# A change to a kernel

A Trainium2 kernel in raw Bass. Each change is traced through the code before it is run; then its result is given, and at the end why.

## The inputs

From the reference program:

~~~python
kernel_name = 'mk_gnn_resnorm_d2_gnn_r8_5178b4'
~~~

The reference program's inputs, by name, type and shape:

~~~text
x: float32 [1250, 768]
src: int32 [21250]
dst: int32 [21250]
L0_gnn_W: float32 [64, 64]
L0_gnn_attn_l: float32 [1, 12, 64]
L0_gnn_attn_r: float32 [1, 12, 64]
L0_gnn_W_res: float32 [64, 64]
L1_gnn_W1: float32 [768, 1024]
L1_gnn_a_src1: float32 [4, 256]
L1_gnn_a_dst1: float32 [4, 256]
L1_gnn_b1: float32 [1024]
L1_gnn_g1: float32 [1024]
L1_gnn_be1: float32 [1024]
L1_gnn_Wr1: float32 [768, 1024]
L1_gnn_br1: float32 [1024]
L1_gnn_W2: float32 [1024, 768]
L1_gnn_a_src2: float32 [1, 768]
L1_gnn_a_dst2: float32 [1, 768]
L1_gnn_b2: float32 [768]
L1_gnn_g2: float32 [768]
L1_gnn_be2: float32 [768]
L1_gnn_Wr2: float32 [1024, 768]
L1_gnn_br2: float32 [768]
~~~

## The kernel

This version passes the check below. Parts that the changes do not touch are left out, as marked.

~~~python
from contextlib import ExitStack
import concourse.bass as bass
from concourse import mybir
F32 = mybir.dt.float32
BF16 = mybir.dt.bfloat16
F16 = mybir.dt.float16
I32 = mybir.dt.int32
U16 = mybir.dt.uint16
ALU = mybir.AluOpType
ACT = mybir.ActivationFunctionType
AX = mybir.AxisListType.X
P = 128
BANK = 512
NO_EDGE_FACTOR = 1.0e29
MAX_FLOOR = -1.0e29
SLOPE = 0.2
LN_EPS = 1e-5
LN_TINY = 2.0 ** -60
class Counter:
    def __init__(self, handle):
        self.handle = handle
        self.value = 0
    def now(self):
        return self, self.value
class Queue:
    def __init__(self):
        self.steps = []
        self.reached = {}
    def after(self, *events):
        for event in events:
            if event is None:
                continue
            counter, value = event
            if self.reached.get(counter, 0) < value:
                self.reached[counter] = value
                self.steps.append(lambda e, c=counter, v=value: e.wait_ge(c.handle, v))
        return self
    def run(self, step, counter=None, by=1):
        if counter is None:
            self.steps.append(step)
            return None
        counter.value += by
        self.steps.append(lambda e: step(e).then_inc(counter.handle, by))
        return counter.now()
    def play(self, engine):
        for step in self.steps:
            step(engine)
def gnn_kernel(nc, x, src, dst, W0, attn_l, attn_r, Wres, W1, a_src1, a_dst1, b1, g1, be1, Wr1, br1,
               W2, a_src2, a_dst2, b2, g2, be2, Wr2, br2, out):
    N, D = x.shape
    E = src.shape[0]
    C0 = W0.shape[0]
    H0 = D // C0
    H1, C1 = a_src1.shape
    HC = H1 * C1
    NT = (N + P - 1) // P
    KT = D // P
    KH = HC // P
    EP = 125
    ET = E // EP
    assert EP * ET == E and ET % 2 == 0 and 2 * C0 == P and HC == 2 * BANK
    rows = [min(P, N - i * P) for i in range(NT)]
    pieces = [(c, min(BANK, N - c)) for c in range(0, N, BANK)]
    pair_units = [range(i, i + 2) for i in range(0, NT, 2)]
    units = [range(0, 4), range(4, 7), range(7, 10)]
    RING = 8
    GT = 5
    GROUPS = ET // GT
    WIN = 64
    assert GROUPS * GT == ET and GROUPS % 2 == 0 and NT % 2 == 0 and (NT // 2) * WIN <= BANK
    x1_dram = nc.dram_tensor("x1_spill", (N, D), F32, kind="Internal").ap()
    base_dram = nc.dram_tensor("base_spill", (N, D), F32, kind="Internal").ap()
    with ExitStack() as ctx:
        def sbuf(name, free, dt=F32, parts=P):
            return ctx.enter_context(nc.sbuf_tensor(name, [parts] + list(free), dt))
        def counter(name):
            return Counter(ctx.enter_context(nc.semaphore(name)))
        LC = sbuf("LC", [NT, N])
        LC2 = LC[:, :, :].rearrange("p a b -> p (a b)")
        R1 = sbuf("R1", [10240])
        R2 = sbuf("R2", [10240])
        R3 = sbuf("R3", [2 * NT * D])
        rowbuf = sbuf("rowbuf", [2, N])
# ... lines 84 to 97 left out
        psum = ctx.enter_context(nc.psum_tensor("psum", [P, 8, BANK], F32))
        banks = [psum[:, b, :] for b in range(8)]
        turn_banks, misc_banks, acc_banks = banks[0:2], banks[2:4], banks[4:8]
        def view(region, start, shape, dt=F32, parts=P):
            n = 1
            for s in shape:
                n *= s
            words = n if dt == F32 or dt == I32 else n // 2
            ap = region[0:parts, start:start + words]
            if dt != F32:
                ap = ap.bitcast(dt)
            if len(shape) == 2:
                ap = ap.rearrange("p (a b) -> p a b", a=shape[0])
            if len(shape) == 3:
                ap = ap.rearrange("p (a b c) -> p a b c", a=shape[0], b=shape[1])
            return ap
        CT = view(R1, 0, [NT, N], U16)
# ... lines 115 to 117 left out
        def edge_view(shape, dt=F32, parts=P):
            ap = view(LC2, edge_at[0], shape, dt, parts)
            n = 1
            for size in shape:
                n *= size
            edge_at[0] += n if dt in (F32, I32) else (n + 1) // 2
            assert edge_at[0] <= NT * N
            return ap
        HOT = GT
# ... lines 127 to 164 left out
        def load(name, dst_ap, src_ap, *waits):
            c = counter("dma_" + name)
            sync.after(*waits)
            return sync.run(lambda e: e.dma_start(dst_ap, src_ap), c, 16)
        def rows_in(name, tile_ap, dram, *waits):
            full = (NT - 1) * P
            a = load(name + "_full", tile_ap[:, 0:NT - 1, :],
                     dram[0:full, :].rearrange("(t p) d -> p t d", p=P), *waits)
            b = load(name + "_last", tile_ap[0:rows[-1], NT - 1, :], dram[full:N, :])
            return a, b
        def spread(vec, parts=P):
            return vec.partition_broadcast(parts)
# ... lines 177 to 190 left out
        ev = pool.run(lambda e: e.memset(zeros, 0.0), c_const)
# ... lines 192 to 202 left out
        c_dve = counter("dve_done")
        c_act = counter("act_done")
        c_pe = counter("pe_done")
# ... lines 206 to 214 left out
        ev = dve.run(lambda e: e.tensor_reduce(group_ends[:, 1:2], groups_f, AX, ALU.max), c_dve)
        dve.after(ev)
        ev = dve.run(lambda e: e.tensor_scalar(group_ends[:, 0:1], group_ends[:, 0:1], float(N - WIN), None, ALU.min),
                     c_dve)
# ... lines 219 to 229 left out
        ev = pe.run(lambda e: e.matmul(banks[4][0:EP, 0:GROUPS], group_ends[:, 0:1].to_broadcast([GROUPS, EP]),
                                       ident[0:GROUPS, 0:GROUPS], start=True, stop=True), c_pe)
        dve.after(ev)
        dve.run(lambda e: e.tensor_copy(base_i[:, 0:GROUPS], banks[2][0:1, 0:GROUPS]), c_dve)
        ev = dve.run(lambda e: e.tensor_reduce(widest, banks[2][0:1, P:P + GROUPS], AX, ALU.max), c_dve)
# ... lines 235 to 238 left out
        ev = dve.run(lambda e: e.tensor_copy(base_all, banks[4][0:EP, 0:GROUPS]), c_dve)
# ... lines 240 to 251 left out
        def load_span(e):
            e.wait_ge(c_dve.handle, ev_span[1])
            span[e.engine] = e.value_load(base_i[0:1, GROUPS:GROUPS + 1], min_val=0, max_val=N)
        def windows_dve(e):
            def tile(t, j, again):
                if again:
                    e.wait_ge(c_win_free.handle, t + (1 - HOT))
                e.tensor_scalar(hot_full[j], iota_h[0:EP, :], src_f[:, bass.ds(t, 1)], None, ALU.is_equal)
                e.tensor_scalar(hot_part[j][:, 0:WIN], iota_h[0:EP, 0:WIN], dst_rel[:, bass.ds(t, 1)],
                                None, ALU.is_equal).then_inc(c_win_hot.handle, 1)
            def add(g, half):
                e.wait_ge(c_win_sum.handle, g + 1)
                base = e.value_load(base_i[0:1, bass.ds(g, 1)], min_val=0, max_val=N - WIN)
                window = CT[:, :, bass.ds(base, WIN)].rearrange("p (b i) w -> p b i w", b=2)
                e.wait_ge(c_win_added.handle, g)
                e.tensor_tensor(window, window, psum_window(half), ALU.add).then_inc(c_win_added.handle, 1)
            def group(g, half):
                for j in range(GT):
                    tile(g * GT + j, j, True)
                    if j == GT // 2:
                        add(g + (-1), 1 - half)
# ... lines 273 to 279 left out
        def psum_window(half):
            return psum[:, 4 * half:4 * half + 2, 0:(NT // 2) * WIN].rearrange("p b (i w) -> p b i w", w=WIN)
        def all_dve(e):
            for g in range(NT // 2):
# ... lines 284 to 296 left out
                e.wait_ge(c_all_hot.handle, (g + 1) * ET)
                e.tensor_scalar(src_f, src_f, float(-2 * P), None, ALU.add).then_inc(c_all_kept.handle, 1)
                e.wait_ge(c_all_kept.handle, 2 * g + 2)
        def dve_counts(e):
            load_span(e)
            with e.If(span[e.engine] < WIN):
                windows_dve(e)
            with e.Else():
                all_dve(e)
        dve.after(ev_rel, ev_CT0)
        dve.steps.append(dve_counts)
        dve.steps.append(lambda e: e.drain().then_inc(c_counted.handle, 1))
        c_counted.value = 1
        ev_counted = c_counted.now()
# ... lines 311 to 329 left out
        def all_pe(e):
            def product(buf, g, start, stop):
                last = None
                for a in range(2):
                    k = 2 * g + a
                    for (c, w), bank in zip(pieces, all_sum[a]):
                        if buf is None:
                            last = e.matmul(bank[0:rows[k], 0:w], zeros[:, 0:rows[k]], zeros[:, 0:w],
                                            start=start, stop=stop)
                        else:
                            last = e.matmul(bank[0:rows[k], 0:w], hot_part[buf][:, a * P:a * P + rows[k]],
                                            hot_full[buf][:, c:c + w], start=False, stop=False)
                return last
            for g in range(NT // 2):
# ... lines 344 to 346 left out
                with e.Fori(0, ET // 2) as r:
                    for buf in range(2):
                        e.wait_ge(c_all_hot.handle, r * 2 + (g * ET + buf + 1))
                        product(buf, g, False, False).then_inc(c_all_free.handle, 1)
                product(None, g, False, True).then_inc(c_all_sum.handle, 1)
        def pe_begin(e):
            load_span(e)
            e.sem_inc(c_all_free.handle, 2)
        def pe_segment(e, n):
            with e.If(span[e.engine] < WIN):
                windows_pe(e, 2 * n)
                windows_pe(e, 2 * n + 1)
            if n == GROUPS // 2 - 1:
                with e.Else():
                    all_pe(e)
# ... lines 362 to 364 left out
        def count_segment():
            n = segments[0]
            if n < GROUPS // 2:
                segments[0] += 1
                pe.steps.append(lambda e: pe_segment(e, n))
        for _ in range(3):
# ... lines 371 to 373 left out
        def side_bank():
            side[0] ^= 1
            return (3, 7)[side[0]]
# ... lines 377 to 381 left out
        ev = pe.run(lambda e: e.transpose(banks[b_w][:, 2 * P:2 * P + C0], Wres_twice.rearrange("p a b -> p (a b)"),
                                          ident[0:C0, 0:C0]), c_pe)
# ... lines 384 to 396 left out
        ev = pe.run(lambda e: e.matmul(banks[b2_][:, 0:2 * H0], W0_twice.rearrange("p a b -> p (a b)"), attnT,
                                       start=True, stop=True), c_pe)
        act.after(ev)
        for half in range(2):
# ... lines 401 to 444 left out
        def mask_tile(k, ev_ln):
            m = rows[k]
            dve.after(ev_ln)
            dve.run(lambda e: e.scalar_tensor_tensor(
                out=LC[0:m, k, :], in0=LC[0:m, k, :], scalar=NO_EDGE_FACTOR, in1=LC[0:m, k, :], op0=ALU.mult,
                op1=ALU.min), c_dve)
            dve.after(ev_diag)
            return dve.run(lambda e: e.tensor_tensor_reduce(
                colbuf[0:m, 0, 0:m], CT[0:m, k, k * P:k * P + m], ident[0:m, 0:m], 1.0, 0.0, ALU.mult, ALU.add,
                diag_count[0:m, k:k + 1]), c_dve)
# ... lines 455 to 479 left out
        ring_free = [None] * RING
        ring_at = [0]
# ... lines 482 to 484 left out
        acc_free = [count_free[1]] * 4
# ... lines 486 to 500 left out
        def edge_maximum(i, row_ap, row_ev, slot, junk):
            m = rows[i]
            dve.after(row_ev, junk_written[0])
            junk_written[0] = dve.run(lambda e: e.tensor_tensor_reduce(
                junk[0:m, :], row_ap[0:m, :], LC[0:m, i, :], 1.0, MAX_FLOOR, ALU.add, ALU.max,
                row_max[0:m, slot:slot + 1]), c_dve)
        def unit_maxima(tiles, slot, dst_col, net):
            n = len(tiles)
            t = row_max[:, slot:slot + net.together * n].rearrange("p (h t) -> p h t", t=n)
            def terms(ap):
                return ap[:, tiles[0]:tiles[-1] + 1, dst_col:dst_col + net.together].rearrange("p t h -> p h t")
            dve.after(junk_written[0])
            ev = dve.run(lambda e: e.tensor_tensor(t, t, terms(att), ALU.add), c_dve)
            dve.after(ev)
            ev = dve.run(lambda e: e.scalar_tensor_tensor(out=t, in0=t, scalar=SLOPE, in1=t, op0=ALU.mult,
                                                          op1=ALU.max), c_dve)
            dve.after(ev)
            return dve.run(lambda e: e.tensor_tensor(t, t, terms(net.att_slope), ALU.subtract), c_dve)
        def relu_row(i, row_ap, row_ev, dst_col, slot, net):
            m = rows[i]
            act.after(row_ev, ring_free[slot])
            return act.run(lambda e: e.activation(ring[0:m, slot, :], row_ap[0:m, :], ACT.Relu,
                                                  bias=net.att_rest[0:m, i, dst_col:dst_col + 1],
                                                  scale=1.0 - SLOPE), c_act)
        def score_row(i, slot, relu_ev, max_slot, max_ev):
            m = rows[i]
            dve.after(relu_ev, max_ev)
            return dve.run(lambda e: e.scalar_tensor_tensor(
                out=ring[0:m, slot, :], in0=ring[0:m, slot, :], scalar=row_max[0:m, max_slot:max_slot + 1],
                in1=LC[0:m, i, :], op0=ALU.subtract, op1=ALU.add), c_dve)
        def columns(s, unit_rows, slots, col_ap, free_evs, bias_of):
            m = rows[s]
            b = turn_at[0] % 2
            turn_at[0] += 1
            pe.after(turn_free[b])
            w = 0
            stretch = {}
            for (slot, ev_s), (h, i) in zip(slots, unit_rows):
                pe.after(ev_s)
                n = rows[i]
                ev = pe.run(lambda e, slot=slot, n=n, w=w: e.transpose(
                    turn_banks[b][0:m, w:w + n], ring[0:n, slot, s * P:s * P + m], ident[0:n, 0:n]), c_pe)
                stretch[h] = stretch.get(h, (w, w))[0], w + n
                w += n
            if s == NT - 1:
                for slot, _ in slots:
                    ring_free[slot] = ev
            act.after(ev, *free_evs)
            for h, (lo, hi) in stretch.items():
                turn_free[b] = act.run(lambda e, h=h, lo=lo, hi=hi: e.activation(
                    col_ap[0:m, lo:hi], turn_banks[b][0:m, lo:hi], ACT.Exp, bias=bias_of(h)), c_act)
            return turn_free[b], stretch
        class Net:
            def __init__(self, together, units, att_slope, att_rest, src_col, dst_col, row_bufs, junk, ring_slots,
                         two_first=False):
                self.together, self.units = together, units
                self.att_slope, self.att_rest, self.src_col, self.dst_col = att_slope, att_rest, src_col, dst_col
                self.row_bufs, self.junk, self.ring_slots = row_bufs, junk, ring_slots
                self.two_first = two_first
            def scale_terms(self, *evs):
                dve.after(*evs)
                n = self.att_slope.shape[2]
                dve.run(lambda e: e.tensor_scalar(self.att_slope, att[:, :, 0:n], SLOPE, None, ALU.mult), c_dve)
                return dve.run(lambda e: e.tensor_scalar(self.att_rest, att[:, :, 0:n], 1.0 - SLOPE, None,
                                                         ALU.mult), c_dve)
        junk_written = [None]
        row_ready = []
        max_free = [None, None]
        def attention(net, n_heads, begin_head, column, use, finish):
            G, U = net.together, len(net.units)
            todo = [(g, u) for g in range(n_heads // G) for u in range(U)]
            made = {}
            row_evs = {}
            row_readers = {}
            def row_buf(h):
                return net.row_bufs[h % len(net.row_bufs)]
            def make_row(h, piece):
                row_readers.setdefault(h, [])
                row_evs[h] = row_of(net.src_col(h), row_buf(h), piece, row_readers.get(h - len(net.row_bufs), []))
            def beside(old, s):
                g, u = old
                if (g + 1) * G >= n_heads:
                    return
                if u == 0 and (g or not net.two_first):
                    begin_head(g + 1, s)
                k = u - (U - 1 - G)
                if 0 <= k < G and s in (1, 4, 7):
                    make_row((g + 1) * G + k, s // 3)
            def rows_of(unit):
                g, u = unit
                return [(h, i) for h in range(g * G, (g + 1) * G) for i in net.units[u]]
            for n in range(len(todo) + 1):
# ... lines 593 to 595 left out
                if new:
# ... lines 597 to 606 left out
                    def maximum(j, h, i, half=half):
                        if j == 0:
                            dve.after(max_free[half // 4])
                        edge_maximum(i, row_buf(h), row_evs[h], half + j, net.junk)
                        row_readers[h].append(junk_written[0])
                    def all_maxima(g=g, u=u, half=half, state=state):
                        state["ev"] = unit_maxima(net.units[u], half, net.dst_col(g * G), net)
                    def relu(j, h, i, state=state):
                        slot = ring_at[0] % net.ring_slots
                        ring_at[0] += 1
                        state[j] = slot, relu_row(i, row_buf(h), row_evs[h], net.dst_col(h), slot, net)
                        row_readers[h].append(state[j][1])
                    def score(j, i, half=half, state=state, new=new):
                        slot, relu_ev = state[j]
                        made[new].append((slot, score_row(i, slot, relu_ev, half + j, state["ev"])))
                        max_free[half // 4] = made[new][-1][1]
                    new_rows = list(enumerate(rows_of(new)))
                    R = len(new_rows)
                    plan = {}
                    for j, (h, i) in new_rows:
                        plan.setdefault(j, []).append(lambda j=j, h=h, i=i: maximum(j, h, i))
                    plan[R - 1].append(all_maxima)
                    for j, (h, i) in new_rows:
                        plan.setdefault(2 * j - 0.5, []).append(lambda j=j, h=h, i=i: relu(j, h, i))
                        plan.setdefault(R + j, []).append(lambda j=j, i=i: score(j, i))
                if not old:
                    for n_at, at in enumerate(sorted(plan)):
                        for step in plan[at]:
                            step()
                        if net.two_first and n_at < NT:
                            begin_head(1, n_at)
                    column(new, 0, rows_of(new), made[new])
                    continue
                for s in range(NT):
                    for at in (s - 0.5, s):
                        for step in plan.get(at, []):
                            step()
                    beside(old, s)
                    if s + 1 < NT:
                        column(old, s + 1, rows_of(old), made[old])
                    elif new:
                        column(new, 0, rows_of(new), made[new])
                    use(old, s, net.units[old[1]])
                finish(old, net.units[old[1]])
        col_free0 = [()] * COLS0
        col_slot = {}
# ... lines 653 to 655 left out
        recip_read = [None]
        c_sum = counter("col_sums")
        for slot in range(RING):
            ring_free[slot] = turned_free[1]
        act.after(ev_LC)
        def unit_number0(unit):
            return unit[0] * len(pair_units) + unit[1]
        def column0(unit, s, unit_rows, slots):
            c = (unit_number0(unit) * NT + s) % COLS0
            col_slot[unit, s] = columns(s, unit_rows, slots, cols0[:, c, :], col_free0[c],
                                        lambda h: att_slope0[0:rows[s], s, h:h + 1])
# ... lines 667 to 746 left out
        ev_x0, x0_read, ev_x1, ev_spill = {}, {}, [], []
# ... lines 748 to 765 left out
        def load_x0(i):
            if i < NT:
                ev_x0[i] = load(f"x0_{i}", x0[0:rows[i], i % X0, :], x[i * P:i * P + rows[i], :], x0_read.get(i - X0),
                                ev_rhs)
        def first_sum(i):
            m = rows[i]
            tile = acc0[0:m, i, :]
            dve.after(acc0_done[0], ev_x0[i])
            ev = x0_read[i] = dve.run(lambda e: e.scalar_tensor_tensor(
                out=tile, in0=tile, scalar=0.0, in1=x0[0:m, i % X0, :], op0=ALU.max, op1=ALU.add), c_dve)
            load_x0(i + X0)
            norm_ready[i] = norm_stats(i, tile, D, [ev])
        def first_norm(i):
            m = rows[i]
            tile = acc0[0:m, i, :]
            dve.after(norm_ready[i])
            ev_x1.append(dve.run(lambda e: e.tensor_scalar(
                tile, tile, moments[0:m, i, 0:1], rstd[0:m, i:i + 1], ALU.subtract, ALU.mult), c_dve))
            ev_spill.append(load(f"x1_out_{i}", x1_dram[i * P:i * P + m, :], tile, ev_x1[-1]))
# ... lines 785 to 787 left out
        def load_first_weights():
            free = [ring_free[s] for s in range(2)]
            w1_ev[0] = [load("w1_0", W1_first, W1[:, 0:C1].rearrange("(k p) c -> p k c", p=P), *free),
                        load("a1s_0", a1_first[0], spread(a_src1[0])),
                        load("a1d_0", a1_first[1], spread(a_dst1[0]))]
        def begin0(g, i):
            pass
        net0 = Net(2, pair_units, att_slope0, view(R1, RING * N, [NT, 2 * H0]), lambda h: h, lambda h: H0 + h,
# ... lines 796 to 807 left out
        ev = act.run(lambda e: e.activation(diag_ln[:, 0:NT - 1], diag_count[:, 0:NT - 1], ACT.Ln, bias=2.0, scale=2.0), c_act)
        ev = act.run(lambda e: e.activation(diag_ln[0:rows[-1], NT - 1:NT], diag_count[0:rows[-1], NT - 1:NT],
                                            ACT.Ln, bias=2.0, scale=2.0), c_act)
# ... lines 811 to 819 left out
        def transpose_rows(src_ap, dst_ap, n_k, tile_evs, *free_evs):
            last = None
            for c, w in pieces:
                for k in range(n_k):
                    b = turn_at[0] % 2
                    turn_at[0] += 1
                    pe.after(turn_free[b])
                    for i in range(c // P, (c + w + P - 1) // P):
                        pe.after(tile_evs[i])
                        ev = pe.run(lambda e, b=b, c=c, i=i, k=k: e.transpose(
                            turn_banks[b][:, i * P - c:i * P - c + rows[i]],
                            src_ap[0:rows[i], i, k * P:(k + 1) * P], ident[0:rows[i], 0:rows[i]]), c_pe)
                    act.after(ev, *free_evs)
                    last = turn_free[b] = act.run(lambda e, b=b, c=c, w=w, k=k: e.copy(
                        dst_ap[:, k, c:c + w], turn_banks[b][:, 0:w]), c_act)
            return last
        ev_x1T = transpose_rows(acc0, x1T, KT, ev_x1, ev_attn0_pe, ev_attn0)
        XL = NT * (C1 + 1)
        base = NT * D
# ... lines 839 to 845 left out
        ring_junk = view(R1, (RING - 1) * N, [N])
# ... lines 847 to 852 left out
        xl_free = [None] * 4
# ... lines 854 to 857 left out
        def begin1(h, i):
# ... lines 859 to 894 left out
            row_ready[:] = [ev]
        def column1(unit, s, unit_rows, slots):
            c = col_at[0] % 3
            col_at[0] += 1
            ev, _ = columns(s, unit_rows, slots, colbuf[:, c, :], [col_free[c]],
                            lambda h: net1.att_slope[0:rows[s], s, 2 * h:2 * h + 1])
            col_slot[unit, s] = c, ev
# ... lines 902 to 917 left out
        def finish1(unit, tiles):
# ... lines 919 to 931 left out
            for j, i in enumerate(tiles):
                n = rows[i]
                acc_free[j] = dve.run(lambda e, j=j, n=n, i=i: e.scalar_tensor_tensor(
                    out=h_buf[0:n, i, h * C1:(h + 1) * C1], in0=acc_banks[j][0:n, 0:C1], scalar=recip[0:n, j:j + 1],
                    in1=b1_b[0:n, :], op0=ALU.mult, op1=ALU.add), c_dve)
            b1_free[0] = recip_read[0] = acc_free[len(tiles) - 1]
            if h == H1 - 1:
                for i in tiles:
                    h_norm[i] = norm_stats(i, h_buf[0:rows[i], i, :], HC, [recip_read[0]])
            if unit == (H1 - 1, len(units) - 2):
                load_residual_weights()
        last_slots = len(units[-1])
        ring_at[0] = (RING - 1 - last_slots - (H1 * NT - last_slots)) % (RING - 1)
        Wr1_k = [view(R1, k * HC, [HC]) for k in range(KT - 2)] + [view(R1, (RING - 1) * N, [HC]),
                                                                    view(R3, base + 2 * XL, [HC])]
        br1_row = view(R3, base + 2 * XL + HC, [HC])
        vecs1 = view(R3, base, [2, HC])
        ones_row = view(R3, base + 2 * HC, [P])
        assert (KT - 2) * HC <= (RING - 1 - last_slots) * N and HC <= N and 2 * HC + P <= XL and H1 % 2 == 0
        assert 2 * HC <= KT * C1 + 2 * C1
        h_norm, ev_wr1, ev_v = {}, [], []
        def load_residual_weights():
            free = [ring_free[s] for s in range(RING - 1 - last_slots)] + [junk_written[0]]
            for k in range(KT - 1):
                ev_wr1.append(load(f"wr1_{k}", Wr1_k[k], Wr1[k * P:(k + 1) * P, :], *free))
            ev_wr1.append(load(f"wr1_{KT - 1}", Wr1_k[KT - 1], Wr1[(KT - 1) * P:KT * P, :], w1_free[0], vec_free[0]))
            ev_v.extend([load("br1", br1_row, spread(br1)),
                         load("g1", vecs1[:, 0, :], spread(g1), xl_free[H1 - 2]),
                         load("be1", vecs1[:, 1, :], spread(be1))])
        dve.after(ev_LC1)
        net1 = Net(1, units, view(R3, vec_at + 3 * C1, [NT, 2 * H1]), view(R1, RING * N, [NT, 2 * H1]),
                   lambda h: 2 * h, lambda h: 2 * h + 1, [rowbuf[:, 0, :], rowbuf[:, 1, :]], ring_junk, RING - 1,
                   two_first=True)
        attention(net1, H1, begin1, column1, use1, finish1)
        ev_attn1 = c_dve.now()
        ev_attn1_pe = c_pe.now()
        ev_or = pool.after(xl_free[H1 - 2]).run(lambda e: e.memset(ones_row, 1.0), counter("ones_row"))
        W2_EARLY = 5
        w2_at = [(KT - 2) * HC] + [(RING - 1 - last_slots) * N + k * D for k in range(W2_EARLY - 1)]
        w2_at += [k * D for k in range(KH - W2_EARLY)]
        W2_k = [view(R1, at, [D]) for at in w2_at]
        assert w2_at[0] + D <= w2_at[1] and w2_at[W2_EARLY - 1] + D <= (RING - 1) * N
        ev_w2 = [load(f"w2_{k}", W2_k[k], W2[k * P:(k + 1) * P, :], ev_attn1, ev_attn1_pe) for k in range(W2_EARLY)]
        ev_h1 = []
        for i in range(NT):
            m = rows[i]
            pair = (i % 2) * 2
            pe.after(*ev_wr1, ev_v[0], ev_or, acc_free[pair], acc_free[pair + 1])
            for half in range(2):
                cols = slice(half * BANK, (half + 1) * BANK)
                for k in range(KT):
                    pe.run(lambda e, k=k, m=m, i=i, cols=cols, b=pair + half: e.matmul(
                        acc_banks[b][0:m, :], x1T[:, k, i * P:i * P + m], Wr1_k[k][:, cols],
                        start=(k == 0), stop=False))
                ev = pe.run(lambda e, m=m, cols=cols, b=pair + half: e.matmul(
                    acc_banks[b][0:m, :], ones_row[0:1, 0:m], br1_row[0:1, cols], start=False, stop=True), c_pe)
            hi = h_buf[0:m, i, :]
            dve.after(h_norm[i], *ev_v)
            e1 = dve.run(lambda e, m=m, i=i, hi=hi: e.scalar_tensor_tensor(
                out=hi, in0=hi, scalar=moments[0:m, i, 0:1], in1=vecs1[0:m, 0, :], op0=ALU.subtract, op1=ALU.mult),
                c_dve)
            dve.after(e1)
            e1 = dve.run(lambda e, m=m, i=i, hi=hi: e.scalar_tensor_tensor(
                out=hi, in0=hi, scalar=rstd[0:m, i:i + 1], in1=vecs1[0:m, 1, :], op0=ALU.mult, op1=ALU.add), c_dve)
            dve.after(e1, ev)
            for half in range(2):
                cols = slice(half * BANK, (half + 1) * BANK)
                e1 = dve.run(lambda e, m=m, hi=hi, cols=cols, b=pair + half: e.scalar_tensor_tensor(
                    out=hi[:, cols], in0=hi[:, cols], scalar=0.0, in1=acc_banks[b][0:m, :], op0=ALU.max,
                    op1=ALU.add), c_dve)
            acc_free[pair] = acc_free[pair + 1] = e1
            ev_h1.append(e1)
        ev_wr1_done = c_pe.now()
        h1T = view(R3, 0, [KH, N])
        tail = KH * N
        a2_b = [view(R3, tail + s * D, [D]) for s in range(2)]
        stage = [view(R3, tail + (2 + s) * D, [D]) for s in range(2)]
        x1_back = [view(R3, tail + (4 + s) * D, [D]) for s in range(2)]
        br2_row = rowbuf[:, 0, 0:D]
        xl2 = view(R2, 0, [NT, D + 1])
        ev_w2 += [load(f"w2_{k}", W2_k[k], W2[k * P:(k + 1) * P, :], ev_wr1_done) for k in range(W2_EARLY, KH)]
        ev_a2 = [load("a2s", a2_b[0], spread(a_src2[0]), ev_h1[-1], ev_wr1_done),
                 load("a2d", a2_b[1], spread(a_dst2[0])), load("br2", br2_row, spread(br2))]
        ev_h1T = transpose_rows(h_buf, h1T, KH, ev_h1, ev_h1[-1])
        assert tail + 6 * D <= 2 * NT * D
        ones2 = rowbuf[:, 0, D:D + P]
        ev_or2 = pool.after(ev_h1[-1], ev_wr1_done).run(lambda e: e.memset(ones2, 1.0), counter("ones_row2"))
        ev_ones2 = pool.after(ev_h1T).run(lambda e: e.memset(xl2, 1.0), counter("xl2_ones"))
        halves = [(0, BANK), (BANK, D - BANK)]
        ev_att2 = None
        for i in range(NT):
            m = rows[i]
            pair = (i % 2) * 2
            pe.after(*ev_w2, ev_h1T, acc_free[pair], acc_free[pair + 1])
            for half, (c, w) in enumerate(halves):
                for k in range(KH):
                    ev = pe.run(lambda e, k=k, m=m, i=i, c=c, w=w, b=pair + half: e.matmul(
                        acc_banks[b][0:m, 0:w], h1T[:, k, i * P:i * P + m], W2_k[k][:, c:c + w],
                        start=(k == 0), stop=(k == KH - 1)), c_pe)
            act.after(ev, ev_ones2)
            for half, (c, w) in enumerate(halves):
                ev = act.run(lambda e, m=m, i=i, c=c, w=w, b=pair + half: e.copy(
                    xl2[0:m, i, c:c + w], acc_banks[b][0:m, 0:w]), c_act)
            acc_free[pair] = acc_free[pair + 1] = ev
            dve.after(ev, *ev_a2)
            for s in range(2):
                dve.after(ev_att2)
                ev_att2 = dve.run(lambda e, i=i, m=m, s=s: e.tensor_tensor_reduce(
                    rowbuf[0:m, 1, 0:D], xl2[0:m, i, 0:D], a2_b[s][0:m, :], 1.0, 0.0, ALU.mult, ALU.add,
                    att[0:m, i, s:s + 1]), c_dve)
        ev_w2_done = c_pe.now()
        Wr2_sb = view(R1, 0, [KH, D])
        ev_wr2 = load("wr2", Wr2_sb, Wr2.rearrange("(k p) c -> p k c", p=P), ev_w2_done)
        x1b_free = [None, None]
        stage_free = [None, None]
        ev_base = []
        for i in range(NT):
            m = rows[i]
            pair = (i % 2) * 2
            s = i % 2
            ev_xb = load(f"x1b_{i}", x1_back[s][0:m, :], x1_dram[i * P:i * P + m, :], *ev_spill, x1b_free[s],
                         ev_h1[-1])
            pe.after(ev_wr2, *ev_a2, ev_or2, acc_free[pair], acc_free[pair + 1])
            for half, (c, w) in enumerate(halves):
                for k in range(KH):
                    pe.run(lambda e, k=k, m=m, i=i, c=c, w=w, b=pair + half: e.matmul(
                        acc_banks[b][0:m, 0:w], h1T[:, k, i * P:i * P + m], Wr2_sb[:, k, c:c + w],
                        start=(k == 0), stop=False))
                ev = pe.run(lambda e, m=m, c=c, w=w, b=pair + half: e.matmul(
                    acc_banks[b][0:m, 0:w], ones2[0:1, 0:m], br2_row[0:1, c:c + w], start=False, stop=True), c_pe)
            dve.after(ev, ev_xb, stage_free[s])
            for half, (c, w) in enumerate(halves):
                ev = dve.run(lambda e, m=m, s=s, c=c, w=w, b=pair + half: e.tensor_tensor(
                    stage[s][0:m, c:c + w], acc_banks[b][0:m, 0:w], x1_back[s][0:m, c:c + w], ALU.add), c_dve)
            acc_free[pair] = acc_free[pair + 1] = ev
            x1b_free[s] = ev
            stage_free[s] = load(f"base_{i}", base_dram[i * P:i * P + m, :], stage[s][0:m, :], ev)
            ev_base.append(stage_free[s])
        ev_wr2_done = c_pe.now()
        cols2 = view(R3, NT * D + 2 * NT, [NT + 1, BANK])
        base_sb = view(R3, 0, [NT, D])
        ev_bl = rows_in("base", base_sb, base_dram, *ev_base, ev_wr2_done)
        vec2_at = NT * (D + 1)
        vecs2 = view(R2, vec2_at, [3, D])
        assert vec2_at + 3 * D <= 10240
        ev_v2 = [load(f"vec2_{n}", vecs2[:, n, :], spread(v), ev_h1T) for n, v in enumerate((b2, g2, be2))]
        for b in range(RING):
            ring_free[b] = ev_wr2_done
        ring_at[0] = 0
        y_bufs = [view_ap for view_ap in (colbuf[:, :, :].rearrange("p a b -> p (a b)")[:, 0:D],
                                          colbuf[:, :, :].rearrange("p a b -> p (a b)")[:, D:2 * D])]
        cols2_free = [None] * (NT + 1)
        col2_at = [0]
        y_free = [col_free[2], col_free[2]]
        c_out = []
        def column2(unit, s, unit_rows, slots):
            c = col2_at[0] % (NT + 1)
            col2_at[0] += 1
            ev, _ = columns(s, unit_rows, slots, cols2[:, c, :], [cols2_free[c]],
                            lambda h: net2.att_slope[0:rows[s], s, 0:1])
            col_ready[unit, s] = c, ev
        def use2(unit, s, tiles):
            pass
        col_ready = {}
        out_n = [0]
        def finish2(unit, tiles):
            at = 0
            for j, i in enumerate(tiles):
                n = rows[i]
                pair = (out_n[0] % 2) * 2
                yb = out_n[0] % 2
                out_n[0] += 1
                pe.after(acc_free[pair], acc_free[pair + 1])
                for s in range(NT):
                    m = rows[s]
                    place, ready = col_ready[unit, s]
                    pe.after(ready)
                    for half, (c, w) in enumerate([(0, BANK), (BANK, D + 1 - BANK)]):
                        ev = pe.run(lambda e, s=s, m=m, n=n, at=at, c=c, w=w, b=pair + half, place=place: e.matmul(
                            acc_banks[b][0:n, 0:w], cols2[0:m, place, at:at + n], xl2[0:m, s, c:c + w],
# ... lines 1112 to 1122 left out
                for half, (c, w) in enumerate(halves):
                    ev = dve.run(lambda e, n=n, r=r, y=y, c=c, w=w, b=pair + half: e.scalar_tensor_tensor(
                        out=y[:, c:c + w], in0=acc_banks[b][0:n, 0:w], scalar=r, in1=vecs2[0:n, 0, c:c + w],
                        op0=ALU.mult, op1=ALU.add), c_dve)
                acc_free[pair] = acc_free[pair + 1] = ev
                ev = norm_stats(i, y, D, [ev])
                dve.after(ev)
# ... lines 1130 to 1133 left out
                ev = dve.run(lambda e, n=n, i=i, y=y: e.scalar_tensor_tensor(
                    out=y, in0=y, scalar=rstd[0:n, i:i + 1], in1=vecs2[0:n, 2, :], op0=ALU.mult, op1=ALU.add), c_dve)
                dve.after(ev)
                ev = dve.run(lambda e, n=n, i=i, y=y: e.tensor_tensor(y, y, base_sb[0:n, i, :], ALU.add), c_dve)
                ev = norm_stats(i, y, D, [ev])
                dve.after(ev)
                ev = dve.run(lambda e, n=n, i=i, y=y: e.tensor_scalar(
                    y, y, moments[0:n, i, 0:1], rstd[0:n, i:i + 1], ALU.subtract, ALU.mult), c_dve)
                y_free[yb] = load(f"out_{i}", out[i * P:i * P + n, :], y, ev)
                c_out.append(y_free[yb])
        net2 = Net(1, units, view(R3, NT * D, [NT, 2]), view(R1, RING * N, [NT, 2]), lambda h: 0, lambda h: 1,
                   [rowbuf[:, 0, :]], ring_junk, RING - 1)
        dve.after(ev_wr2_done, *ev_base)
        act.after(*ev_base)
        act.after(net2.scale_terms(ev_att2))
        row_ready[:] = [ev_att2]
        attention(net2, 1, begin0, column2, use2, finish2)
        sync.after(*c_out)
        block = ctx.enter_context(nc.Block())
        @block.sync
        def _(e):
            sync.play(e)
        @block.tensor
        def _(e):
            pe.play(e)
        @block.scalar
        def _(e):
            act.play(e)
        @block.vector
        def _(e):
            dve.play(e)
        @block.gpsimd
        def _(e):
            pool.play(e)
_INS = ['x', 'src', 'dst', 'L0_gnn_W', 'L0_gnn_attn_l', 'L0_gnn_attn_r', 'L0_gnn_W_res', 'L1_gnn_W1',
        'L1_gnn_a_src1', 'L1_gnn_a_dst1', 'L1_gnn_b1', 'L1_gnn_g1', 'L1_gnn_be1', 'L1_gnn_Wr1', 'L1_gnn_br1',
        'L1_gnn_W2', 'L1_gnn_a_src2', 'L1_gnn_a_dst2', 'L1_gnn_b2', 'L1_gnn_g2', 'L1_gnn_be2', 'L1_gnn_Wr2',
        'L1_gnn_br2']
def kernel(**inputs):
# ... lines 1173 to 1178 left out
    for name in _INS:
        a = _np.ascontiguousarray(inputs[name])
        arrays[f"in_{name}_dram"] = a
        args.append(nc.dram_tensor(f"in_{name}_dram", a.shape, _mybir.dt.from_np(a.dtype), kind="ExternalInput").ap())
    out = nc.dram_tensor("out_dram", inputs['x'].shape, _mybir.dt.float32, kind="ExternalOutput").ap()
# ... lines 1184 to 1187 left out
~~~

## The check

Each version is built for the chip and then run in the instruction-level simulator with its race detector on. The run must end, and the outputs must be finite and agree with the reference within bounds. A version can fail by a data race, a semaphore race, a deadlock, NaN or inf, wrong values, a read of memory that it has not written, or a refusal by the build. The simulator fills memory that was never written with NaN and refuses most reads of bytes that still belong to an earlier tile.

## Change 1, to the kernel above

~~~diff
--- before.py
+++ after.py
@@ -566,7 +566,7 @@
         junk_written = [None]
         row_ready = []
         max_free = [None, None]
-        def attention(net, n_heads, begin_head, column, use, finish):
+        def attention(net, n_heads, begin_head, column, use, finish, before_columns=lambda: None):
             G, U = net.together, len(net.units)
             todo = [(g, u) for g in range(n_heads // G) for u in range(U)]
             made = {}
@@ -635,6 +635,7 @@
                             step()
                         if net.two_first and n_at < NT:
                             begin_head(1, n_at)
+                    before_columns()
                     column(new, 0, rows_of(new), made[new])
                     continue
                 for s in range(NT):
@@ -949,7 +950,7 @@
         ones_row = view(R3, base + 2 * HC, [P])
         assert (KT - 2) * HC <= (RING - 1 - last_slots) * N and HC <= N and 2 * HC + P <= XL and H1 % 2 == 0
         assert 2 * HC <= KT * C1 + 2 * C1
-        h_norm, ev_wr1, ev_v = {}, [], []
+        h_norm, ev_wr1, ev_v, ev_or = {}, [], [], []
         def load_residual_weights():
             free = [ring_free[s] for s in range(RING - 1 - last_slots)] + [junk_written[0]]
             for k in range(KT - 1):
@@ -958,6 +959,8 @@
             ev_v.extend([load("br1", br1_row, spread(br1)),
                          load("g1", vecs1[:, 0, :], spread(g1), xl_free[H1 - 2]),
                          load("be1", vecs1[:, 1, :], spread(be1))])
+            pool.after(xl_free[H1 - 2])
+            ev_or.append(pool.run(lambda e: e.memset(ones_row, 1.0), counter("ones_row")))
         dve.after(ev_LC1)
         net1 = Net(1, units, view(R3, vec_at + 3 * C1, [NT, 2 * H1]), view(R1, RING * N, [NT, 2 * H1]),
                    lambda h: 2 * h, lambda h: 2 * h + 1, [rowbuf[:, 0, :], rowbuf[:, 1, :]], ring_junk, RING - 1,
@@ -965,7 +968,6 @@
         attention(net1, H1, begin1, column1, use1, finish1)
         ev_attn1 = c_dve.now()
         ev_attn1_pe = c_pe.now()
-        ev_or = pool.after(xl_free[H1 - 2]).run(lambda e: e.memset(ones_row, 1.0), counter("ones_row"))
         W2_EARLY = 5
         w2_at = [(KT - 2) * HC] + [(RING - 1 - last_slots) * N + k * D for k in range(W2_EARLY - 1)]
         w2_at += [k * D for k in range(KH - W2_EARLY)]
@@ -976,7 +978,7 @@
         for i in range(NT):
             m = rows[i]
             pair = (i % 2) * 2
-            pe.after(*ev_wr1, ev_v[0], ev_or, acc_free[pair], acc_free[pair + 1])
+            pe.after(*ev_wr1, ev_v[0], *ev_or, acc_free[pair], acc_free[pair + 1])
             for half in range(2):
                 cols = slice(half * BANK, (half + 1) * BANK)
                 for k in range(KT):
@@ -1005,18 +1007,31 @@
         h1T = view(R3, 0, [KH, N])
         tail = KH * N
         a2_b = [view(R3, tail + s * D, [D]) for s in range(2)]
-        stage = [view(R3, tail + (2 + s) * D, [D]) for s in range(2)]
-        x1_back = [view(R3, tail + (4 + s) * D, [D]) for s in range(2)]
+        x1_back = [view(R3, tail + (2 + s) * D, [D]) for s in range(2)]
+        junk2_at = tail + 5 * D
+        junk2 = view(R3, junk2_at, [N], BF16)
+        att_slope2 = view(R3, junk2_at + N // 2 + 1, [NT, 2])
+        assert junk2_at + N // 2 + 1 + 2 * NT <= 2 * NT * D
         br2_row = rowbuf[:, 0, 0:D]
+        ones2 = rowbuf[:, 0, D:D + P]
         xl2 = view(R2, 0, [NT, D + 1])
+        units2 = [range(0, 3), range(3, 6), range(6, NT)]
+        first_slot = RING - len(units2[0])
+        wr2_at = [(KH - W2_EARLY) * D + k * D for k in range(2)] + [k * D for k in range(KH - W2_EARLY)]
+        wr2_at += [w2_at[0] + k * D for k in range(2)]
+        Wr2_k = [view(R3, tail + 4 * D, [D])] + [view(R1, at, [D]) for at in wr2_at]
+        WR2_EARLY = 3
+        assert wr2_at[1] + D <= w2_at[0] and wr2_at[-1] + D <= first_slot * N and len(Wr2_k) == KH
         ev_w2 += [load(f"w2_{k}", W2_k[k], W2[k * P:(k + 1) * P, :], ev_wr1_done) for k in range(W2_EARLY, KH)]
         ev_a2 = [load("a2s", a2_b[0], spread(a_src2[0]), ev_h1[-1], ev_wr1_done),
                  load("a2d", a2_b[1], spread(a_dst2[0])), load("br2", br2_row, spread(br2))]
+        ev_wr2 = [load(f"wr2_{k}", Wr2_k[k], Wr2[k * P:(k + 1) * P, :], ev_wr1_done, ev_h1[-1])
+                  for k in range(WR2_EARLY)]
+        pool.after(ev_h1[-1], ev_wr1_done)
+        ev_or2 = pool.run(lambda e: e.memset(ones2, 1.0), counter("ones_row2"))
         ev_h1T = transpose_rows(h_buf, h1T, KH, ev_h1, ev_h1[-1])
-        assert tail + 6 * D <= 2 * NT * D
-        ones2 = rowbuf[:, 0, D:D + P]
-        ev_or2 = pool.after(ev_h1[-1], ev_wr1_done).run(lambda e: e.memset(ones2, 1.0), counter("ones_row2"))
-        ev_ones2 = pool.after(ev_h1T).run(lambda e: e.memset(xl2, 1.0), counter("xl2_ones"))
+        pool.after(ev_h1T)
+        ev_ones2 = pool.run(lambda e: e.memset(xl2[:, :, D:D + 1], 1.0), counter("xl2_ones"))
         halves = [(0, BANK), (BANK, D - BANK)]
         ev_att2 = None
         for i in range(NT):
@@ -1040,44 +1055,47 @@
                     rowbuf[0:m, 1, 0:D], xl2[0:m, i, 0:D], a2_b[s][0:m, :], 1.0, 0.0, ALU.mult, ALU.add,
                     att[0:m, i, s:s + 1]), c_dve)
         ev_w2_done = c_pe.now()
-        Wr2_sb = view(R1, 0, [KH, D])
-        ev_wr2 = load("wr2", Wr2_sb, Wr2.rearrange("(k p) c -> p k c", p=P), ev_w2_done)
-        x1b_free = [None, None]
-        stage_free = [None, None]
+        ev_wr2 += [load(f"wr2_{k}", Wr2_k[k], Wr2[k * P:(k + 1) * P, :], ev_w2_done) for k in range(WR2_EARLY, KH)]
         ev_base = []
-        for i in range(NT):
-            m = rows[i]
-            pair = (i % 2) * 2
-            s = i % 2
-            ev_xb = load(f"x1b_{i}", x1_back[s][0:m, :], x1_dram[i * P:i * P + m, :], *ev_spill, x1b_free[s],
-                         ev_h1[-1])
-            pe.after(ev_wr2, *ev_a2, ev_or2, acc_free[pair], acc_free[pair + 1])
-            for half, (c, w) in enumerate(halves):
-                for k in range(KH):
-                    pe.run(lambda e, k=k, m=m, i=i, c=c, w=w, b=pair + half: e.matmul(
-                        acc_banks[b][0:m, 0:w], h1T[:, k, i * P:i * P + m], Wr2_sb[:, k, c:c + w],
-                        start=(k == 0), stop=False))
-                ev = pe.run(lambda e, m=m, c=c, w=w, b=pair + half: e.matmul(
-                    acc_banks[b][0:m, 0:w], ones2[0:1, 0:m], br2_row[0:1, c:c + w], start=False, stop=True), c_pe)
-            dve.after(ev, ev_xb, stage_free[s])
-            for half, (c, w) in enumerate(halves):
-                ev = dve.run(lambda e, m=m, s=s, c=c, w=w, b=pair + half: e.tensor_tensor(
-                    stage[s][0:m, c:c + w], acc_banks[b][0:m, 0:w], x1_back[s][0:m, c:c + w], ALU.add), c_dve)
-            acc_free[pair] = acc_free[pair + 1] = ev
-            x1b_free[s] = ev
-            stage_free[s] = load(f"base_{i}", base_dram[i * P:i * P + m, :], stage[s][0:m, :], ev)
-            ev_base.append(stage_free[s])
-        ev_wr2_done = c_pe.now()
-        cols2 = view(R3, NT * D + 2 * NT, [NT + 1, BANK])
+        x1_back_free = [None, None]
+        def base_stage():
+            for i in range(NT):
+                m = rows[i]
+                pair = (i % 2) * 2
+                s = i % 2
+                ev_xb = load(f"x1b_{i}", x1_back[s][0:m, :], x1_dram[i * P:i * P + m, :], *ev_spill, x1_back_free[s],
+                             ev_h1[-1])
+                pe.after(*ev_wr2, *ev_a2, ev_or2, acc_free[pair], acc_free[pair + 1])
+                for half, (c, w) in enumerate(halves):
+                    for k in range(KH):
+                        pe.run(lambda e, k=k, m=m, i=i, c=c, w=w, b=pair + half: e.matmul(
+                            acc_banks[b][0:m, 0:w], h1T[:, k, i * P:i * P + m], Wr2_k[k][:, c:c + w],
+                            start=(k == 0), stop=False))
+                    ev = pe.run(lambda e, m=m, c=c, w=w, b=pair + half: e.matmul(
+                        acc_banks[b][0:m, 0:w], ones2[0:1, 0:m], br2_row[0:1, c:c + w], start=False, stop=True), c_pe)
+                dve.after(ev, ev_xb)
+                for half, (c, w) in enumerate(halves):
+                    ev = dve.run(lambda e, m=m, s=s, c=c, w=w, b=pair + half: e.tensor_tensor(
+                        x1_back[s][0:m, c:c + w], acc_banks[b][0:m, 0:w], x1_back[s][0:m, c:c + w], ALU.add), c_dve)
+                acc_free[pair] = acc_free[pair + 1] = ev
+                x1_back_free[s] = load(f"base_{i}", base_dram[i * P:i * P + m, :], x1_back[s][0:m, :], ev)
+                ev_base.append(x1_back_free[s])
+            ev_wr2_done = c_pe.now()
+            ev_bl.extend(rows_in("base", base_sb, base_dram, *ev_base, ev_wr2_done))
+            act.after(ev_wr2_done)
+            for b in range(first_slot):
+                ring_free[b] = ev_wr2_done
+        ev_bl = []
+        cols2 = view(R3, NT * D, [NT + 1, BANK])
+        assert NT * D + (NT + 1) * BANK <= junk2_at
         base_sb = view(R3, 0, [NT, D])
-        ev_bl = rows_in("base", base_sb, base_dram, *ev_base, ev_wr2_done)
         vec2_at = NT * (D + 1)
         vecs2 = view(R2, vec2_at, [3, D])
         assert vec2_at + 3 * D <= 10240
         ev_v2 = [load(f"vec2_{n}", vecs2[:, n, :], spread(v), ev_h1T) for n, v in enumerate((b2, g2, be2))]
-        for b in range(RING):
-            ring_free[b] = ev_wr2_done
-        ring_at[0] = 0
+        for b in range(first_slot, RING):
+            ring_free[b] = ev_w2_done
+        ring_at[0] = first_slot
         y_bufs = [view_ap for view_ap in (colbuf[:, :, :].rearrange("p a b -> p (a b)")[:, 0:D],
                                           colbuf[:, :, :].rearrange("p a b -> p (a b)")[:, D:2 * D])]
         cols2_free = [None] * (NT + 1)
@@ -1141,13 +1159,11 @@
                     y, y, moments[0:n, i, 0:1], rstd[0:n, i:i + 1], ALU.subtract, ALU.mult), c_dve)
                 y_free[yb] = load(f"out_{i}", out[i * P:i * P + n, :], y, ev)
                 c_out.append(y_free[yb])
-        net2 = Net(1, units, view(R3, NT * D, [NT, 2]), view(R1, RING * N, [NT, 2]), lambda h: 0, lambda h: 1,
-                   [rowbuf[:, 0, :]], ring_junk, RING - 1)
-        dve.after(ev_wr2_done, *ev_base)
-        act.after(*ev_base)
+        net2 = Net(1, units2, att_slope2, view(R1, RING * N, [NT, 2]), lambda h: 0, lambda h: 1,
+                   [rowbuf[:, 1, :]], junk2, RING)
         act.after(net2.scale_terms(ev_att2))
         row_ready[:] = [ev_att2]
-        attention(net2, 1, begin0, column2, use2, finish2)
+        attention(net2, 1, begin0, column2, use2, finish2, base_stage)
         sync.after(*c_out)
         block = ctx.enter_context(nc.Block())
         @block.sync
~~~

### Trace

1. The hunks, in order.
- `attention` gains `before_columns`, called after the first unit's plan and before `column(new, 0, ...)`.
- The `ones_row` memset moves into `load_residual_weights`; `ev_or` becomes a list.
- Region R3: `stage` goes, `x1_back` moves to `tail + 2 * D`, and `junk2`, `att_slope2` and `Wr2_k[0]` arrive. Region R1: the other `Wr2_k` pieces.
- The `xl2` memset shrinks to column D.
- The Wr2 load is cut into eight, three of them early.
- The base loop becomes `base_stage`, adds in place in `x1_back`, and stores from it.
- `cols2` moves to `NT * D`; ring slots start at `first_slot`.
- `net2` takes `units2`, `rowbuf[:, 1, :]`, `junk2` and RING slots. `dve.after(ev_wr2_done, *ev_base)` and `act.after(*ev_base)` go.

2. Sizes. `units` ends at 10, so NT = 10. HC = 1024 and KH = 8. D is a multiple of 128; with KT = 6, D = 768. The assert `w2_at[0] + D <= w2_at[1]` gives 4864 <= 4N, so N >= 1216. The view of R1 at 8N with `[NT, 2 * H0]`, H0 = 12 (C0 = 64), must fit 10240, so N <= 1250. N = 1250 is taken below; the last tile has 98 rows. R3 has 15360 words.

3. New R3 map: `tail` = 10000; `a2_b` 10000..11536; `x1_back[0]` 11536..12304; `x1_back[1]` 12304..13072; `Wr2_k[0]` 13072..13840; `junk2` 13840..14465; `att_slope2` 14466..14486. `cols2` is 7680 + 512c, c = 0..10, ending at 13312. The asserts hold: 13312 <= 13840 and 14486 <= 15360. But `cols2` overlaps h1T, `a2_b`, both `x1_back` buffers and the first part of `Wr2_k[0]`; each overlap needs an order.

4. `ones_row`: does the earlier memset hit live bytes? It sits at 7680 + 2048 = 9728, inside the first XL buffer (7680..10250). `pool.after(xl_free[H1 - 2])` is the same event that guards the `vecs1` load beside it. The PE takes `*ev_or` before reading it. This closes.

5. Wr2 pieces. `wr2_at` is 2304, 3072, 0, 768, 1536, 4096, 4864. Early ones are `Wr2_k[0]`, R1 2304..3072 and 3072..3840; they wait on `ev_wr1_done` and `ev_h1[-1]`. Late W2 pieces occupy 0..2304 and `W2_k[0]` starts at 4096, so they are disjoint. The other five wait on `ev_w2_done`, covering the overlap of 4864..5632 with `W2_k[1]` at 5000. The last ends at 5632 <= 6250, where ring slot 5 begins. All eight are in `*ev_wr2` before the first matmul. This closes.

6. `xl2`: is anything unwritten read? ACT copies columns 0..D, the pool sets column D, and the PE reads 0..D of valid rows. ACT waits on `ev_ones2`, whose pool wait is `ev_h1T`. This closes.

7. Ring. Unit 0 has three rows in slots 5, 6, 7, freed by `ev_w2_done`. `base_stage` then gives slots 0..4 `ev_wr2_done`; unit 1 takes slots 0, 1, 2. Wr2 in R1 ends below slot 5. The order holds.

8. `rowbuf`: the row now lives in `rowbuf[:, 1, :]`, leaving `br2_row` and `ones2` in half 0. DVE scratch in half 1 is ended by `ev_att2`, which is in `row_ready`. `row_of` is left out, so its wait is not traced. `junk2` as BF16 is an elementwise output in SBUF, while the accumulator result is fp32 `row_max`; nothing printed forbids it.

9. Now the deferred `cols2` overlaps. h1T: `act.after(ev_wr2_done)` precedes the first `columns` exponent, and that event covers all base matmuls, also for `Wr2_k[0]`. `a2_b`: `act.after(net2.scale_terms(ev_att2))` puts ACT behind its DVE readers. These two close.

10. `x1_back` against `cols2`. In `base_stage`, tile 8 uses buffer 0 and tile 9 buffer 1. DVE writes the buffer in place after the matmuls:
`x1_back[s][0:m, c:c + w], acc_banks[b][0:m, 0:w], x1_back[s][0:m, c:c + w], ALU.add`
and then a DMA reads it: `x1_back_free[s] = load(f"base_{i}", ..., x1_back[s][0:m, :], ev)`.
`cols2` slot 7 is 11264..11776, slots 8, 9 and 10 follow up to 13312. Slot 7 shares 11536..11776 with buffer 0; slots 8 to 10 lie in the buffers except for the last words of slot 10.

11. Which events stand between those uses and ACT's writes? Stores of tiles 0..7 are covered: load `x1b_{i}` waits on `x1_back_free[s]`, and DVE waits on `ev_xb`. Stores of tiles 8 and 9 are waited on only by `rows_in("base", ..., *ev_base, ev_wr2_done)`, which is on the sync queue. ACT waits in `base_stage` only on `ev_wr2_done`, a PE count. The PE's tile 9 matmuls wait on tile 7's DVE add through `acc_free`, so that count covers neither the DVE adds of tiles 8 and 9 nor their stores.

12. Does ACT pick up a later order before slot 7? First trip of `attention`: unit 0's maxima, relus and scores, then `base_stage`, then `column(new, 0)` writes slot 0. Second trip, old = unit 0: s = 0 writes slot 1, and s = 6 calls `column(old, 7)`, writing slot 7. Its waits are `act.after(ev, *free_evs)`: `ev` is a PE transpose of unit 0 rows, whose scores were made by DVE before the base adds, and `cols2_free[7]` starts as `None`. ACT's relus for unit 1 wait on `row_ev` and `ring_free[slot]`, which is `ev_wr2_done`. `beside` returns at once, as n_heads is 1; `use2` is `pass`.

13. Could `finish2` close it? Its partly unseen lines may wait for `ev_bl`, but `finish(old, ...)` runs after the whole s loop, when slots 7, 8, 9 and slot 10 (unit 1's column 0) have been queued on ACT. Only slot 10's transposes depend on scores that come after the base adds; that still does not order the DMA. The lines missing near `if new:` are shared with the earlier networks and are not shown, so they are not relied on. The removed `act.after(*ev_base)` was the wait that covered this set.

14. The Trainium skill's page on DMA says the order a kernel has is the completion semaphore, and that only the full increment shows completion. Here ACT never waits on those of base stores 8 and 9 before overwriting their source bytes.

15. Weighing: the ACT write of `cols2` slots 7 to 10 against the base stores' reads (and the DVE adds of tiles 8 and 9) is unordered on every schedule. The values could still come out right if the stores win in time, but the race detector looks at order. No deadlock or build fault was found ahead of it. Forecast: a data race in R3, words 11536..13072.

Verdict before the run: it fails with a data race (chance of passing: 10 in 100).

### Result

The version failed with a data race.

~~~text
RaceCondition: Single-core race (core 0)
WRITE(R3) without proper synchronization with prior op READ(R3) that updates dma_base_8 to 16, but this WRITE only waited on dma_base_8 >= 0. The prior op is SDMA packets on HWDGE queue of SP (qSPDynamicHW) engines 0,1,2,3,4,5,6,7,8,9,10,11,12,13,14,15 (#97 on engine 0).
Prior Instruction I-211 :  SP DMACopy wait:S[dve_done]>=1144 out=[dt.float32@base_spill_set+786432:[[768, 128], [1, 768]]] in=[dt.float32@R3_set+11536:[[15360, 128], [1, 768]]] queue=qSPDynamicHW mode=Copy oob_is_err=True cce_op=AluOpType.bypass single_packet=False ant_dge_precooked=True  update:S[dma_base_8]+=16
Current Instruction I-10127 : ACT Activation wait:S[pe_done]>=3777 out=[dt.float32@R3_set+11264:[[15360, 128], [1, 384]]] in=[dt.float32@psum_set+512:[[4096, 128], [1, 384]], dt.float32@R3_set+14480:[[15360, 128], [1, 1]], 1, 0] func=ActivationFunctionType.Exp  update:S[act_done]++1
~~~

## Trying a fix

Step 11 already found this fault. The message's READ is `dma_base_8`, tile 8's store from `x1_back[0]` at 11536; its WRITE is ACT's exponent into `cols2` slot 7 at 11264, 384 words. ACT waited only on `pe_done`, so it needs the stores in `ev_base`.

~~~diff
--- before.py
+++ after.py
@@ -1083,5 +1083,5 @@
             ev_wr2_done = c_pe.now()
             ev_bl.extend(rows_in("base", base_sb, base_dram, *ev_base, ev_wr2_done))
-            act.after(ev_wr2_done)
+            act.after(ev_wr2_done, *ev_base)
             for b in range(first_slot):
                 ring_free[b] = ev_wr2_done
~~~

When `base_stage` reaches the wait, `ev_base` holds all ten store events, each a full count of 16 on its own counter. Every `cols2` write follows it, and each store follows its DVE adds, so slots 7 to 10 are ordered. The stores need only work queued ahead of the columns, so no cycle arises. The remaining risk is a second fault later in `finish2` or the third unit, partly in left-out lines. Chance of passing: 87 in 100.

The patched version passed the check.

The run confirms the patched order under the check; the patched version was not run on a chip. The patch cures the fault with more order than needed. ACT now waits before slot 0, though slots 0 to 6 end at 11264, below both buffers. That gives up their possible overlap with the last stores. A narrower place is `column2`, at the first use of slot 7; that version was not run. The forecast's risk in `finish2` did not appear.

## Why change 1 failed

The deciding rule: a count of matmuls says nothing of stores that come after them; the Trainium skill's DMA page says that the order a kernel has is the completion semaphore, and that only its full increment shows completion. Before the change, the removed `act.after(*ev_base)` ordered `cols2` behind the staging buffers. A chip could store overwritten words as base values; whether timing hides that is not run.

The trace in hindsight. The trace's forecast was right, and for the right cause. Steps 10 and 12 decided it, with step 11's finding on what ACT waits for.

Step 11 is false in "Stores of tiles 0..7 are covered". For ACT the chain is tile 9's matmuls, tile 7's add, `x1b_7`, store 5. So for slots 7 to 9 not all of these stores are covered; 7 hangs on the adds of tiles 8 and 9, which that step itself calls uncovered. The patched version waits on the whole list, so it does not rest on that claim.

Step 15 is false in calling the write of slot 10 unordered against the DVE adds of tiles 8 and 9. As step 13 found, the transposes for slot 10 wait for scores that DVE makes after those adds. Stores 8 and 9 remain unordered against it.

Step 13 leaves lines near `if new:` and in `finish2` open. The failing run settles that the unseen lines did not order the store of tile 8 before the write of slot 7. For slots 7 to 9 the unordered DVE adds are likely a second face of the fault; waiting on `ev_base` removes both, since each store waits for its tile's adds.

To carry over. When a change drops a consumer's wait on stores and replaces it with a wait on other work, such as matmuls, check each buffer laid over the stores' source: follow the wait chain to the last DMA that it really covers, tile by tile.
